# A change to a kernel

A Trainium2 kernel in Tile for eight cores. Each change is traced through the code before it is run; then its result is given, and at the end why.

## The inputs

From the reference program:

~~~python
kernel_name = 'mk_seq_preln_d1_jaxref_r8_8495e8'
~~~

The reference program's inputs, by name, type and shape, before any split over the cores:

~~~text
L0_attn_x: bfloat16 [4, 1024, 256]
L0_attn_z: bfloat16 [4, 256, 256]
L0_attn_W_bc: bfloat16 [128, 256]
L0_attn_W_dt: bfloat16 [256, 64]
L0_attn_b_dt: bfloat16 [256]
L0_attn_A_log: bfloat16 [256, 32]
L0_attn_D_param: bfloat16 [256]
L0_ffn_conv_w: bfloat16 [256, 2]
L0_ffn_Wq: bfloat16 [256, 128]
L0_ffn_Wk: bfloat16 [256, 128]
L0_ffn_Wv: bfloat16 [256, 256]
L0_ffn_Wg: bfloat16 [256, 256]
L0_ffn_router_w: bfloat16 [16, 16, 2]
L0_ffn_Wout: bfloat16 [256, 256]
~~~

## The kernel

This version passes the check below.

~~~python
import math
from contextlib import ExitStack
import concourse.bass as bass
from concourse import mybir
from concourse.libnrt import (
    PhysicalAddress,
    get_dma_mask_from_physical,
    logical_to_physical_core_id,
)
F32 = mybir.dt.float32
BF = mybir.dt.bfloat16
HF = mybir.dt.float16
OP = mybir.AluOpType
ACT = mybir.ActivationFunctionType
AX = mybir.AxisListType
ENG = mybir.EngineType
GROUPS = [list(range(8))]
EPS = 1e-5
NG = 32
KC = 6
def input_shard_spec():
    return {
        "L0_attn_x": (("core_a", "core_b"), None, None),
        "L0_attn_W_dt": ("hbm", None),
        "L0_attn_b_dt": ("hbm",),
        "L0_attn_A_log": ("hbm", None),
        "L0_attn_D_param": ("hbm",),
    }
def kernel(tc, ins, outs):
    nc = tc.nc
    V, S, G, T = nc.vector, nc.scalar, nc.gpsimd, nc.tensor
    out = outs[0]
    x = ins["L0_attn_x"]
    with ExitStack() as st:
        P = st.enter_context(tc.tile_pool(name="cst", bufs=1))
        PS = st.enter_context(tc.tile_pool(name="ps", bufs=1, space=bass.MemoryType.PSUM))
        early = st.enter_context(ExitStack())
        F = early.enter_context(tc.tile_pool(name="front", bufs=1))
        L = early.enter_context(tc.tile_pool(name="loop", bufs=3))
        psf = st.enter_context(ExitStack())
        PF = psf.enter_context(tc.tile_pool(name="psf", bufs=1, space=bass.MemoryType.PSUM))
        st.enter_context(tc.manual_schedule(engines={ENG.PE, ENG.Activation, ENG.DVE, ENG.Pool, ENG.SP}))
        def bank(i, name, dt=F32):
            return (PS if i < 4 else PF).tile([128, 512 if dt == F32 else 1024], dt, name=name, tag=f"b{i}")
        yrecv = P.tile([128, 8, 128], F32, name="yrecv")
        PIECES = ((0, 2), (2, 3), (3, 4))
        evs = [P.tile([128, 8, 256 * (b - a)], BF, name=f"ev{a}") for a, b in PIECES]
        S.preload_act_table_set("natural_log_exp_and_others")
        xb = P.tile([128, 8, 256], BF, name="xb")
        xr = x[0].rearrange("(c p) d -> p c d", p=128)
        wbc = F.tile([128, 256], BF, name="wbc")
        wdt = F.tile([128, 64], BF, name="wdt")
        alog = F.tile([128, 32], BF, name="alog")
        bdr = F.tile([128, 2, 128], BF, name="bdr")
        nc.sync.dma_start(out=wbc[:], in_=ins["L0_attn_W_bc"][:, :])
        nc.scalar.dma_start(out=wdt[:], in_=ins["L0_attn_W_dt"][:, :])
        for j in range(4):
            (nc.sync if j % 2 == 0 else nc.scalar).dma_start(
                out=xb[:, 2 * j : 2 * j + 2], in_=xr[:, 2 * j : 2 * j + 2]
            )
        nc.scalar.dma_start(
            out=bdr[:, 0], in_=ins["L0_attn_b_dt"][:].unsqueeze(0).broadcast_to([128, 128])
        )
        nc.sync.dma_start(
            out=alog[:], in_=ins["L0_attn_A_log"][:, :]
        )
        nc.sync.dma_start(
            out=bdr[:, 1], in_=ins["L0_attn_D_param"][:].unsqueeze(0).broadcast_to([128, 128])
        )
        idb = F.tile([128, 128], BF, name="idb")
        idf = P.tile([128, 128], F32, name="idf")
        zer = F.tile([128, 512], HF, name="zer")
        G.memset(zer[:], 0.0)
        for t in (idb, idf):
            G.memset(t[:], 0.0)
            G.affine_select(
                out=t[:], in_=t[:], compare_op=OP.not_equal, fill=1.0, base=0,
                pattern=[[-1, 128]], channel_multiplier=1,
            )
        eps = P.tile([128, 1], F32, name="eps")
        G.memset(eps[:], EPS)
        off = (V.partition_id() % 2) * 128
        off_g = (G.partition_id() % 2) * 128
        idh = P.tile([128, 128], HF, name="idh")
        V.tensor_copy(out=idh[:], in_=idb[:])
        ktr = [F.tile([128, 1024], HF, name=f"kt{i}") for i in range(4)]
        for t in ktr:
            G.memset(t[:, 0:1], 0.0)
        wsum = F.tile([128, 1], F32, name="wsum")
        V.tensor_reduce(out=wsum[:], in_=wbc[:], axis=AX.X, op=OP.add)
        V.tensor_scalar(out=wsum[:], in0=wsum[:], scalar1=1.0 / 256, scalar2=None, op0=OP.mult)
        wcf = F.tile([128, 256], F32, name="wcf")
        V.tensor_scalar(out=wcf[:], in0=wbc[:], scalar1=wsum[:], scalar2=None, op0=OP.subtract)
        warm = bank(7, "warm")
        def spin(n):
            for _ in range(n):
                T.matmul(warm[:], zer[:, 0:128], zer[:], start=True, stop=True)
        spin(5)
        pw = bank(6, "pw", BF)
        pc = bank(4, "pc")
        pt = bank(5, "pt")
        T.transpose(pw[0:64, 0:128], wdt[:], idb[:])
        spin(1)
        wdtT = F.tile([64, 128], F32, name="wdtT")
        V.tensor_copy(out=wdtT[:], in_=pw[0:64, 0:128])
        for k in range(2):
            T.transpose(pt[:, 128 * k : 128 * k + 128], wcf[:, 128 * k : 128 * k + 128], idf[:])
        for k in range(2):
            T.matmul(
                pc[:, 128 * k : 128 * k + 128], wcf[0:64, 128 * k : 128 * k + 128], wdtT[:],
                start=True, stop=True,
            )
        wall = F.tile([128, 2, 2, 192], HF, name="wall")
        ptv = pt[:, 0:256].rearrange("p (k n) -> p k n", k=2)[:, :, 64:128]
        pcv = pc[:, 0:256].rearrange("p (k n) -> p k n", k=2)
        S.copy(out=wall[:, 0, :, 128:192], in_=ptv)
        S.copy(out=wall[:, 0, :, 0:128], in_=pcv)
        st6 = F.tile([128, 8, 6], F32, name="st6")
        mv = F.tile([128, 8, 2], F32, name="mv")
        v8 = F.tile([128, 8], F32, name="v8")
        lv = F.tile([128, 8], F32, name="lv")
        rstd = P.tile([128, 8], F32, name="rstd")
        r2 = F.tile([128, 8], F32, name="r2")
        std = F.tile([128, 8], F32, name="std")
        nmean = F.tile([128, 8], F32, name="nmean")
        def stats(cs):
            for c in cs:
                V.bn_stats(out=st6[:, c], in_=xb[:, c])
                if c:
                    V.bn_aggr(out=mv[:, c - 1], in_=st6[:, c - 1])
        stats((0, 1, 2, 3, 4))
        V.tensor_tensor(out=wall[:, 1, :, 0:128], in0=pcv, in1=wall[:, 0, :, 0:128], op=OP.subtract)
        V.tensor_tensor(out=wall[:, 1, :, 128:192], in0=ptv, in1=wall[:, 0, :, 128:192], op=OP.subtract)
        stats((5, 6, 7))
        V.bn_aggr(out=mv[:, 7], in_=st6[:, 7])
        V.tensor_scalar(out=v8[:], in0=mv[:, :, 1], scalar1=EPS, scalar2=None, op0=OP.add)
        V.tensor_scalar(out=nmean[:], in0=mv[:, :, 0], scalar1=-1.0, scalar2=None, op0=OP.mult)
        xT = F.tile([128, 2, 1024], BF, name="xT")
        for j in range(4):
            pk = PS.tile([128, 2, 512], BF, name=f"pk{j}", tag=f"b{j}")
            for c in (2 * j, 2 * j + 1):
                for k in range(2):
                    T.transpose(
                        pk[:, k, 128 * (c % 2) : 128 * (c % 2) + 128], xb[:, c, 128 * k : 128 * k + 128], idb[:]
                    )
            S.copy(out=xT[:, :, 256 * j : 256 * j + 256], in_=pk[:, :, 0:256])
            if j == 1:
                aneg = P.tile([128, 32], F32, name="aneg")
                S.activation(aneg[:], alog[:], ACT.Exp)
                S.mul(out=aneg[:], in_=aneg[:], mul=-1.0)
        S.activation(lv[:], v8[:], ACT.Ln)
        S.activation(rstd[:], lv[:], ACT.Exp, scale=-0.5)
        S.activation(r2[:], lv[:], ACT.Exp, scale=-1.0)
        S.preload_act_table(ACT.Softplus)
        pd = [bank((4, 5, 6, 7)[i], f"pd{i}") for i in range(4)]
        def pdv(c):
            return pd[c // 2][:, 128 * (c % 2) : 128 * (c % 2) + 128]
        def by_position(o, c, lo, hi):
            n = 0
            for a in range(2):
                for k in range(2):
                    T.matmul(
                        o, xT[:, k, 128 * c : 128 * c + 128], wall[:, a, k, lo:hi],
                        start=(n == 0), stop=(n == 3), skip_group_check=True,
                    )
                    n += 1
        for c in range(8):
            by_position(pdv(c), c, 0, 128)
        bct = F.tile([128, 8, 64], F32, name="bct")
        pbc = bank(0, "pbc")
        for c in range(8):
            by_position(pbc[:, 64 * c : 64 * c + 64], c, 128, 192)
        dtT = F.tile([128, 1024], F32, name="dtT")
        zd = F.tile([128, 8, 128], F32, name="zd")
        d32 = F.tile([128, 8, 128], F32, name="d32")
        xcr = F.tile([128, 8, 128], F32, name="xcr")
        duh = F.tile([128, 8, 128], HF, name="duh")
        cth = F.tile([128, 8, 32], HF, name="cth")
        ctT = F.tile([32, 1024], HF, name="ctT")
        dBs, dCs = {}, {}
        def diag(ds, g, col, n, name):
            ds[g] = L.tile([128, n, 128], HF, name=name)
            G.affine_select(
                out=ds[g][:], in_=bct[:, 0:n, col : col + 1].broadcast_to([128, n, 128]), compare_op=OP.is_equal,
                fill=0.0, base=0, pattern=[[0, n], [-1, 128]], channel_multiplier=1,
            )
        def diag_b(g):
            diag(dBs, g, g, 8, "dB")
        def diag_c(g):
            diag(dCs, g, 32 + g, KC, "dC")
        def centre(eng, off, c):
            eng.tensor_scalar(
                out=xcr[:, c], in0=xb[:, c, bass.ds(off, 128)], scalar1=nmean[:, c : c + 1],
                scalar2=r2[:, c : c + 1], op0=OP.add, op1=OP.mult,
            )
        ptd = [bank(2 + h, f"ptd{h}") for h in range(2)]
        for h in range(2):
            for c in range(4 * h, 4 * h + 4):
                V.scalar_tensor_tensor(
                    out=zd[:, c], in0=pdv(c), scalar=rstd[:, c : c + 1], in1=bdr[:, 0],
                    op0=OP.mult, op1=OP.add,
                )
            S.activation(d32[:, 4 * h : 4 * h + 4], zd[:, 4 * h : 4 * h + 4], ACT.Softplus)
            if h == 0:
                S.copy(out=bct[:], in_=pbc[:].rearrange("p (c n) -> p c n", c=8))
            for c in range(4):
                T.transpose(ptd[h][:, 128 * c : 128 * c + 128], d32[:, 4 * h + c], idf[:])
        S.preload_act_table(ACT.Exp)
        for c in range(6):
            centre(G, off_g, c)
        diag_b(0)
        diag_b(1)
        for c in range(6, 8):
            centre(V, off, c)
        V.tensor_copy(out=cth[:], in_=bct[:, :, 32:64])
        pct = bank(1, "pct", HF)
        for c in range(8):
            T.transpose(pct[0:32, 128 * c : 128 * c + 128], cth[:, c], idh[:])
        for h in range(2):
            cs = slice(4 * h, 4 * h + 4)
            V.tensor_tensor(out=duh[:, cs], in0=d32[:, cs], in1=xcr[:, cs], op=OP.mult)
        V.tensor_copy(out=ctT[:], in_=pct[0:32, :])
        psf.close()
        psw = st.enter_context(ExitStack())
        PW = psw.enter_context(
            tc.tile_pool(name="psw", bufs=2, space=bass.MemoryType.PSUM, reuse_waits="tile")
        )
        cbs, ats, wps, zs, kTs = {}, {}, {}, {}, {}
        def load_c(g):
            a = 128 * KC if g < NG - 1 else 0
            cbs[g] = L.tile([128, 1024 - a], HF, name="cb" if a else "cl", bufs=4 if a else 1)
            nc.sync.dma_start(
                out=cbs[g][:], in_=ctT[g : g + 1, a:1024].unsqueeze(1).broadcast_to([1, 128, 1024 - a])
            )
        def decay(g):
            ats[g] = L.tile([128, 1024], HF, name="at")
            S.activation(ats[g][:], dtT[:], ACT.Exp, scale=aneg[:, g : g + 1])
        def inject(g):
            wps[g] = PW.tile([128, 1024], F32, name="wp")
            for c in range(8):
                T.matmul(
                    wps[g][:, 128 * c : 128 * c + 128], duh[:, c], dBs[g][:, c], start=True, stop=True,
                    skip_group_check=True,
                )
        def scan(g):
            V.tensor_tensor_scan(
                out=ktr[g % 4][:, 1:1024], data0=wps[g][:, 0:1023], data1=ats[g][:, 1:1024], initial=0.0,
                op0=OP.add, op1=OP.mult,
            )
        def scan_half(g, h):
            k, a, b = ktr[g % 4], 512 * h, 512 * h + 512
            V.tensor_tensor_scan(
                out=k[:, max(a, 1) : b], data0=wps[g][:, max(a, 1) - 1 : b - 1], data1=ats[g][:, max(a, 1) : b],
                initial=k[:, a - 1 : a] if h else 0.0, op0=OP.add, op1=OP.mult,
            )
        def turn(g):
            pk = bank(2 + g % 2, f"kT{g}", HF)
            k = ktr[g % 4]
            for c in range(KC):
                T.transpose(pk[:, 128 * c : 128 * c + 128], k[:, 128 * c : 128 * c + 128], idh[:])
            kTs[g] = L.tile([128, KC, 128], HF, name="kTs")
            S.copy(out=kTs[g][:].rearrange("p c d -> p (c d)"), in_=pk[:, 0 : 128 * KC])
        def sums_turned(g):
            for c in range(KC):
                T.matmul(
                    yp[c // 4][:, 128 * (c % 4) : 128 * (c % 4) + 128], dCs[g][:, c], kTs[g][:, c],
                    start=False, stop=False, skip_group_check=True,
                )
        def read(g):
            a = 128 * KC
            zs[g] = L.tile([128, 1024], HF, name="z")
            (V if g % 2 == 0 else G).tensor_tensor(
                out=zs[g][:, a:1024], in0=ktr[g % 4][:, a:1024], in1=cbs[g][:], op=OP.mult
            )
        def sums(g, cs):
            for c in cs:
                T.matmul(
                    yp[c // 4][:, 128 * (c % 4) : 128 * (c % 4) + 128], zs[g][:, 128 * c : 128 * c + 128], idh[:],
                    start=False, stop=(g == NG - 1), skip_group_check=True,
                )
        load_c(0)
        load_c(1)
        load_c(2)
        inject(0)
        ats[0] = L.tile([128, 1024], HF, name="at")
        for h in range(2):
            S.activation(ats[0][:, 512 * h : 512 * h + 512], ptd[h][:], ACT.Exp, scale=aneg[:, 0:1])
        for h in range(2):
            S.copy(out=dtT[:, 512 * h : 512 * h + 512], in_=ptd[h][:])
        scan(0)
        decay(1)
        off_s = (S.partition_id() % 2) * 128
        inject(1)
        yp = [bank(r, f"yp{r}") for r in range(2)]
        for r in range(2):
            T.matmul(yp[r][:], zer[:, 0:128], zer[:], start=True, stop=False, skip_group_check=True)
        xce = F.tile([128, 8, 128], F32, name="xce")
        due = F.tile([128, 8, 128], F32, name="due")
        xst = F.tile([128, 8, 128], F32, name="xst")
        gbc = F.tile([128, 8, 32], F32, name="gbc")
        gt_ = F.tile([128, 8], F32, name="gt_")
        def own(step):
            if step == 0:
                pass
            elif step == 1:
                V.tensor_tensor(out=gbc[:], in0=bct[:, :, 0:32], in1=bct[:, :, 32:64], op=OP.mult)
                V.tensor_reduce(out=gt_[:], in_=gbc[:], axis=AX.X, op=OP.add)
                V.tensor_tensor(out=std[:], in0=v8[:], in1=rstd[:], op=OP.mult)
            elif 2 <= step < 6:
                cs = slice(2 * step - 4, 2 * step - 2)
                G.tensor_tensor(out=due[:, cs], in0=d32[:, cs], in1=xcr[:, cs], op=OP.mult)
            elif 6 <= step < 10:
                for c in (2 * step - 12, 2 * step - 11):
                    S.mul(out=due[:, c], in_=due[:, c], mul=gt_[:, c : c + 1])
                    S.mul(out=xce[:, c], in_=xcr[:, c], mul=v8[:, c : c + 1])
            elif 10 <= step < 14:
                cs = slice(2 * step - 20, 2 * step - 18)
                G.tensor_tensor(
                    out=xce[:, cs], in0=xce[:, cs], in1=bdr[:, 1].unsqueeze(1).broadcast_to([128, 2, 128]),
                    op=OP.mult,
                )
                for c in (2 * step - 20, 2 * step - 19):
                    S.mul(out=xst[:, c], in_=xb[:, c, bass.ds(off_s, 128)], mul=std[:, c : c + 1])
            elif 14 <= step < 22:
                c = step - 14
                sl = slice(128 * (c % 4), 128 * (c % 4) + 128)
                for t in (due, xce, xst):
                    T.matmul(yp[c // 4][:, sl], idf[:], t[:, c], start=False, stop=False, skip_group_check=True)
        wk = P.tile([128, 2, 128], BF, name="wk")
        wv = P.tile([128, 2, 256], BF, name="wv")
        wq = P.tile([128, 2, 128], BF, name="wq")
        wg = P.tile([128, 2, 256], BF, name="wg")
        wo = P.tile([128, 2, 256], BF, name="wo")
        rw = P.tile([128, 256, 2], BF, name="rw")
        cwb = P.tile([128, 2, 2], BF, name="cwb")
        cwf = P.tile([128, 2, 2], F32, name="cwf")
        wgp = P.tile([128, 2, 16, 16], BF, name="wgp")
        wkr = P.tile([128, 4, 2, 128], HF, name="wkr")
        wkl = P.tile([128, 4, 2, 128], HF, name="wkl")
        rc = P.tile([128, 3, 64, 4], F32, name="rc")
        rs = P.tile([128, 3, 64, 4], F32, name="rs")
        xr_ = P.tile([128, 3, 32, 2, 4], F32, name="xr_")
        mask = P.tile([128, 4, 4, 16], F32, name="mask")
        def wload(t, key):
            nc.sync.dma_start(out=t[:], in_=ins[key][:, :].rearrange("(k p) n -> p k n", p=128))
        def load_ffn_a():
            wload(wk, "L0_ffn_Wk")
            wload(wv, "L0_ffn_Wv")
            nc.sync.dma_start(
                out=rw[:].rearrange("p d r -> p (d r)"),
                in_=ins["L0_ffn_router_w"][:, :, :].flatten().unsqueeze(0).broadcast_to([128, 512]),
            )
            nc.sync.dma_start(out=cwb[:], in_=ins["L0_ffn_conv_w"][:, :].rearrange("(k p) r -> p k r", p=128))
        def load_ffn_b():
            wload(wq, "L0_ffn_Wq")
            wload(wg, "L0_ffn_Wg")
            wop = ins["L0_ffn_Wout"][:, :].rearrange("(h e) n -> e h n", e=16)
            for k in range(2):
                nc.sync.dma_start(out=wo[:, k], in_=wop[8 * k : 8 * k + 8])
        def prep_steps():
            S.copy(out=cwf[:], in_=cwb[:])
            yield
            S.copy(out=wkr[:, 0], in_=wk[:])
            yield
            for k in range(2):
                S.copy(out=wgp[:, k], in_=wg[:, k].rearrange("p (h e) -> p e h", e=16))
                yield
            wk3 = wk[:].rearrange("p k (h i) -> p (k h) i", i=4)
            for dl in range(3):
                for i in range(4):
                    ang = (dl + 1) / 10000.0 ** (i / 4.0)
                    S.mul(out=rc[:, dl, :, i], in_=wk3[:, :, i], mul=math.cos(ang))
                    yield
                    S.mul(out=rs[:, dl, :, i], in_=wk3[:, :, i], mul=math.sin(ang))
                    yield
        prep = prep_steps()
        for g in range(NG):
            if 3 <= g + 3 < NG:
                load_c(g + 3)
            if 0 < g < NG - 1:
                scan(g)
            if g:
                turn(g - 1)
            if g + 2 < NG:
                decay(g + 2)
            if g:
                read(g - 1)
            if g + 2 < NG:
                diag_b(g + 2)
            if g < NG - 1:
                diag_c(g)
            if 2 <= g + 1 < NG:
                inject(g + 1)
            own(g)
            if g:
                sums_turned(g - 1)
                sums(g - 1, range(KC, 8))
            if g == 2:
                load_ffn_a()
            if g == 4:
                load_ffn_b()
            if g == 11:
                cc = st.enter_context(
                    tc.collective(replica_groups=GROUPS, shared_outs=[yrecv[:]] + [e[:] for e in evs], sems=4)
                )
            if g >= 12:
                for _ in range(2):
                    next(prep, None)
        last = NG - 1
        z = zs[last] = L.tile([128, 1024], HF, name="z")
        def read_last(eng, a, b):
            eng.tensor_tensor(out=z[:, a:b], in0=ktr[last % 4][:, a:b], in1=cbs[last][:, a:b], op=OP.mult)
        scan_half(last, 0)
        read_last(G, 0, 384)
        read_last(V, 384, 512)
        scan_half(last, 1)
        read_last(V, 512, 1024)
        S.preload_act_table_set("natural_log_exp_and_others")
        ysend = P.tile([128, 8, 128], F32, name="ysend")
        for h in range(2):
            sums(last, range(4 * h, 4 * h + 4))
            for c in range(4 * h, 4 * h + 4):
                o_, i_ = ysend[:, c], yp[h][:, 128 * (c % 4) : 128 * (c % 4) + 128]
                if c in (4, 5, 6):
                    V.tensor_scalar(out=o_, in0=i_, scalar1=rstd[:, c : c + 1], scalar2=None, op0=OP.mult)
                else:
                    S.mul(out=o_, in_=i_, mul=rstd[:, c : c + 1])
        inc = cc.remote_dma_broadcast_einops(
            yrecv[:], ysend[:], remote_sem=cc.sems[0], rearrange="R P S F -> S P R F"
        )
        cc.wait_inc(cc.sems[0], inc, acquire=[yrecv[:]])
        x1 = yrecv[:].rearrange("p (l f) d -> p l (f d)", l=4)
        early.close()
        psw.close()
        PF = st.enter_context(tc.tile_pool(name="psz", bufs=1, space=bass.MemoryType.PSUM, reuse_waits="tile"))
        Q = st.enter_context(tc.tile_pool(name="tail", bufs=1, reuse_waits="tile"))
        kb = [bank(4 + l, f"kb{l}") for l in range(4)]
        def spin2(n, o=None):
            for _ in range(n):
                T.matmul((o or kb[3])[:], idh[:], wv[:].rearrange("p k n -> p (k n)"), start=True, stop=True)
        spin2(24)
        for _ in prep:
            pass
        def rotate(dl):
            c4 = rc[:, dl].rearrange("p (h r) i -> p h r i", r=2)
            s4 = rs[:, dl].rearrange("p (h r) i -> p h r i", r=2)
            G.tensor_tensor(out=xr_[:, dl, :, 0], in0=c4[:, :, 0], in1=s4[:, :, 1], op=OP.add)
            G.tensor_tensor(out=xr_[:, dl, :, 1], in0=c4[:, :, 1], in1=s4[:, :, 0], op=OP.subtract)
            xf = xr_[:, dl].rearrange("p h r i -> p (h r i)")
            hf = wkr[:, dl + 1].rearrange("p k n -> p (k n)")
            S.copy(out=hf, in_=xf)
            G.tensor_tensor(out=wkl[:, dl + 1].rearrange("p k n -> p (k n)"), in0=xf, in1=hf, op=OP.subtract)
        rotate(0)
        rotate(1)
        rd = Q.tile([128, 256], F32, name="rd")
        V.tensor_tensor(out=rd[:], in0=rw[:, :, 0], in1=rw[:, :, 1], op=OP.subtract)
        wvr = Q.tile([128, 2, 256], F32, name="wvr")
        V.tensor_tensor(out=wvr[:], in0=wv[:], in1=rd[:].unsqueeze(1).broadcast_to([128, 2, 256]), op=OP.mult)
        wdf = Q.tile([128, 2, 16], F32, name="wdf")
        wvm = Q.tile([128, 32], F32, name="wvm")
        wv3 = wv[:].rearrange("p k (h e) -> p (k h) e", e=16)
        V.tensor_reduce(out=wvm[:], in_=wv3, axis=AX.X, op=OP.add)
        V.tensor_reduce(
            out=wdf[:].rearrange("p k h -> p (k h)"),
            in_=wvr[:].rearrange("p k (h e) -> p (k h) e", e=16), axis=AX.X, op=OP.add,
        )
        V.tensor_scalar(out=wvm[:], in0=wvm[:], scalar1=1.0 / 16, scalar2=None, op0=OP.mult)
        wd = Q.tile([128, 2, 16], HF, name="wd")
        V.tensor_copy(out=wd[:], in_=wdf[:])
        wvc = Q.tile([128, 2, 16, 16], HF, name="wvc")
        for k in range(2):
            V.tensor_tensor(
                out=wvc[:, k].rearrange("p e h -> p h e"), in0=wv3[:, 16 * k : 16 * k + 16],
                in1=wvm[:, 16 * k : 16 * k + 16].unsqueeze(2).broadcast_to([128, 16, 16]), op=OP.subtract,
            )
        s26 = Q.tile([128, 4, 6], F32, name="s26")
        mv2 = Q.tile([128, 4, 2], F32, name="mv2")
        rs2 = Q.tile([128, 4], F32, name="rs2")
        for l in range(4):
            V.bn_stats(out=s26[:, l], in_=x1[:, l])
            if l:
                V.bn_aggr(out=mv2[:, l - 1], in_=s26[:, l - 1])
        V.bn_aggr(out=mv2[:, 3], in_=s26[:, 3])
        lv2 = Q.tile([128, 4], F32, name="lv2")
        S.activation(lv2[:], mv2[:, :, 1], ACT.Ln, bias=eps[:])
        S.activation(rs2[:], lv2[:], ACT.Exp, scale=-0.5)
        xn = Q.tile([128, 4, 256], F32, name="xn")
        for l in range(4):
            V.tensor_scalar(
                out=xn[:, l], in0=x1[:, l], scalar1=mv2[:, l, 0:1], scalar2=rs2[:, l : l + 1],
                op0=OP.subtract, op1=OP.mult,
            )
        S.preload_act_table(ACT.Silu)
        G.memset(mask[:], 0.0)
        for l in range(4):
            G.memset(mask[:, l, 0 : l + 1], 1.0)
        m0 = Q.tile([128, 2, 384], F32, name="m0")
        xcv = Q.tile([128, 2, 512], F32, name="xcv")
        xs = Q.tile([128, 2, 512], F32, name="xs")
        xsT = Q.tile([128, 2, 2, 512], HF, name="xsT")
        px = [bank(k, f"px{k}") for k in range(2)]
        for l in range(4):
            for k in range(2):
                T.transpose(
                    px[k][:, 128 * l : 128 * l + 128], xn[:, l, 128 * k : 128 * k + 128], idf[:]
                )
        spin2(12)
        S.mul(out=m0[:, 0], in_=px[0][:, 0:384], mul=cwf[:, 0, 0:1])
        S.mul(out=xcv[:, 0, 0:128], in_=px[0][:, 0:128], mul=cwf[:, 0, 1:2])
        for o_, i_, tap in ((m0[:, 1], px[1][:, 0:384], 0), (xcv[:, 1, 0:128], px[1][:, 0:128], 1)):
            V.tensor_scalar(out=o_, in0=i_, scalar1=cwf[:, 1, tap : tap + 1], scalar2=None, op0=OP.mult)
        for k in range(2):
            V.scalar_tensor_tensor(
                out=xcv[:, k, 128:512], in0=px[k][:, 128:512], scalar=cwf[:, k, 1:2], in1=m0[:, k],
                op0=OP.mult, op1=OP.add,
            )
        for k in range(2):
            S.activation(xsT[:, 0, k], xcv[:, k], ACT.Silu)
        for k in range(2):
            S.activation(xs[:, k], xcv[:, k], ACT.Silu)
            V.tensor_tensor(out=xsT[:, 1, k], in0=xs[:, k], in1=xsT[:, 0, k], op=OP.subtract)
        rotate(2)
        def proj(o, l, *terms, first=True, last=True):
            n, end = 0, 2 * len(terms) - 1
            for a, w_ in terms:
                for k in range(2):
                    T.matmul(
                        o, xsT[:, a, k, 128 * l : 128 * l + 128], w_(k), start=(first and n == 0),
                        stop=(last and n == end), skip_group_check=True,
                    )
                    n += 1
        def keys(l, m, part):
            dl = l - m
            hi = lambda k: wkr[:, dl, k]
            terms = [[(0, hi)], [(1, hi)]]
            if dl:
                terms[0].append((0, lambda k: wkl[:, dl, k]))
            proj(kb[l][:, 128 * m : 128 * m + 128], m, *terms[part], first=part == 0 and m == 0, last=part == 1)
        pdl = bank(3, "pdl")[:, 0:64]
        pq = bank(2, "pq")
        pv = [bank(i, f"pv{i}") for i in range(2)]
        for l in range(4):
            proj(pdl[:, 16 * l : 16 * l + 16], l, (0, lambda k: wd[:, k]))
        for l in range(4):
            proj(
                pv[l // 2][:, 256 * (l % 2) : 256 * (l % 2) + 256], l,
                (0, lambda k: wvc[:, k].rearrange("p e h -> p (e h)")),
            )
        for part in range(2):
            for l in range(4):
                proj(
                    pq[:, 128 * l : 128 * l + 128], l, (part, lambda k: wq[:, k]), first=part == l == 0,
                    last=part == 1,
                )
            for l in range(2):
                for m in range(l + 1):
                    keys(l, m, part)
        for l in range(2, 4):
            for m in range(l + 1):
                for part in range(2):
                    keys(l, m, part)
        q = Q.tile([128, 4, 128], F32, name="q")
        th = Q.tile([128, 64], F32, name="th")
        vv = Q.tile([128, 4, 256], HF, name="vv")
        sg = Q.tile([128, 4, 256], HF, name="sg")
        S.activation(th[:], pdl, ACT.Abs)
        S.activation(th[:], th[:], ACT.Tanh, scale=0.5)
        S.activation(q[:].rearrange("p l d -> p (l d)"), pq[:], ACT.Silu)
        for i in range(2):
            S.copy(out=vv[:, 2 * i : 2 * i + 2].rearrange("p l d -> p (l d)"), in_=pv[i][:])
        rt = Q.tile([128, 4, 16], F32, name="rt")
        eq = Q.tile([128, 4, 4, 16], F32, name="eq")
        cnt = Q.tile([128, 4, 16], F32, name="cnt")
        inv = Q.tile([128, 4, 16], F32, name="inv")
        ws = Q.tile([128, 4, 16], F32, name="ws")
        ew = Q.tile([128, 4, 4, 16], F32, name="ew")
        V.tensor_scalar(out=rt[:].rearrange("p l h -> p (l h)"), in0=pdl, scalar1=0.0, scalar2=None, op0=OP.is_ge)
        V.tensor_tensor(
            out=eq[:], in0=rt[:].unsqueeze(1).broadcast_to([128, 4, 4, 16]),
            in1=rt[:].unsqueeze(2).broadcast_to([128, 4, 4, 16]), op=OP.is_equal,
        )
        G.tensor_tensor(out=eq[:], in0=eq[:], in1=mask[:], op=OP.mult)
        G.tensor_tensor(out=cnt[:], in0=eq[:, :, 0], in1=eq[:, :, 1], op=OP.add)
        G.tensor_tensor(out=inv[:], in0=eq[:, :, 2], in1=eq[:, :, 3], op=OP.add)
        G.tensor_tensor(out=cnt[:], in0=cnt[:], in1=inv[:], op=OP.add)
        prod = Q.tile([128, 4, 4, 128], F32, name="prod")
        qk = Q.tile([128, 4, 4, 16], F32, name="qk")
        wgt = Q.tile([128, 4, 4, 16], HF, name="wgt")
        wvt = Q.tile([128, 10, 16, 16], HF, name="wvt")
        sq = Q.tile([128, 4, 256], F32, name="sq")
        var = Q.tile([128, 4, 16], F32, name="var")
        rso = Q.tile([128, 4, 16], HF, name="rso")
        grs = Q.tile([128, 4, 16, 16], HF, name="grs")
        gt = Q.tile([128, 4, 256], HF, name="gt")
        gT = Q.tile([128, 4, 2, 128], HF, name="gT")
        fin = Q.tile([128, 1024], BF, name="fin")
        po = {}
        def scores(l):
            n = l + 1
            V.tensor_tensor(
                out=prod[:, l, 0:n], in0=kb[l][:, 0 : 128 * n].rearrange("p (m d) -> p m d", d=128),
                in1=q[:, l : l + 1].broadcast_to([128, n, 128]), op=OP.mult,
            )
            V.tensor_reduce(
                out=qk[:, l, 0:n].rearrange("p m h -> p (m h)"),
                in_=prod[:, l, 0:n].rearrange("p m (h e) -> p (m h) e", e=8), axis=AX.X, op=OP.add,
            )
        def mix(l):
            n = l + 1
            b0 = l * (l + 1) // 2
            V.scalar_tensor_tensor(
                out=wgt[:, l, 0:n], in0=qk[:, l, 0:n], scalar=0.5 * 8.0 ** -0.5, in1=ew[:, l, 0:n],
                op0=OP.mult, op1=OP.mult,
            )
            V.tensor_tensor(
                out=wvt[:, b0 : b0 + n],
                in0=vv[:, 0:n].rearrange("p m (e h) -> p m e h", h=16),
                in1=wgt[:, l, 0:n].unsqueeze(2).broadcast_to([128, n, 16, 16]), op=OP.mult,
            )
            po[l] = bank((0, 1, 4, 5)[l], f"po{l}")[:, 0:256]
            for m in range(n):
                T.matmul(
                    po[l], idh[:], wvt[:, b0 + m].rearrange("p e h -> p (e h)"), start=(m == 0), stop=(m == l),
                    skip_group_check=True,
                )
        def square(l):
            S.activation(sq[:, l], po[l], ACT.Square, scale=0.25)
        def variance(l):
            V.tensor_reduce(
                out=var[:, l], in_=sq[:, l].rearrange("p (e h) -> p h e", h=16), axis=AX.X, op=OP.add
            )
        lv3 = Q.tile([128, 4, 16], F32, name="lv3")
        def norm(a, b):
            sl = slice(a, b)
            S.activation(lv3[:, sl], var[:, sl], ACT.Ln, bias=eps[:])
            S.activation(rso[:, sl], lv3[:, sl], ACT.Exp, scale=-0.5)
        def gate(l):
            V.tensor_tensor(
                out=grs[:, l], in0=sg[:, l].rearrange("p (e h) -> p e h", h=16),
                in1=rso[:, l].unsqueeze(1).broadcast_to([128, 16, 16]), op=OP.mult,
            )
            V.tensor_tensor(
                out=gt[:, l], in0=po[l], in1=grs[:, l].rearrange("p e h -> p (e h)"), op=OP.mult,
            )
        def send(i):
            a, b = PIECES[i]
            for arm in tc.SwitchCoreId([ENG.Pool, ENG.SP]):
                me = arm.logical % 8
                cores = [logical_to_physical_core_id(arm.logical - me + r, arm.node_id_4) for r in range(8)]
                to = PhysicalAddress.from_phys(cores[0], node_id=arm.node_id_4)
                masks = [get_dma_mask_from_physical(c, cores[0]) for c in cores]
                if me:
                    cc.remote_dma(
                        evs[i][:, me], fin[:, 256 * a : 256 * b], remote_sem=cc.sems[1 + i], pid=to.pnc,
                        routing_id=to.rid, dma_engine_mask=masks[me],
                    )
                else:
                    for l in range(a, b):
                        nc.sync.dma_start(out=out[l, 0:128], in_=fin[:, 256 * l : 256 * l + 256])
                    cc.wait_inc(
                        cc.sems[1 + i], sum(m.bit_count() for m in masks[1:]), acquire=[evs[i][:]]
                    )
                    for l in range(a, b):
                        nc.sync.dma_start(
                            out=out[l, 128:1024].rearrange("(c p) d -> p c d", p=128),
                            in_=evs[i][:, 1:8, 256 * (l - a) : 256 * (l - a) + 256],
                        )
        pg = [bank(2 + i, f"pg{i}") for i in range(2)]
        for l in range(4):
            proj(
                pg[l // 2][:, 256 * (l % 2) : 256 * (l % 2) + 256], l,
                (0, lambda k: wgp[:, k].rearrange("p e h -> p (e h)")),
            )
        for i in range(2):
            S.activation(sg[:, 2 * i : 2 * i + 2].rearrange("p l d -> p (l d)"), pg[i][:], ACT.Silu)
        scores(0)
        V.reciprocal(out=inv[:], in_=cnt[:])
        V.scalar_tensor_tensor(
            out=ws[:], in0=th[:].rearrange("p (l h) -> p l h", l=4), scalar=1.0, in1=inv[:], op0=OP.add, op1=OP.mult
        )
        G.tensor_tensor(
            out=ew[:], in0=eq[:], in1=ws[:].unsqueeze(2).broadcast_to([128, 4, 4, 16]), op=OP.mult
        )
        scores(1)
        def flip(l0, n, b1):
            pgt = bank(b1, f"pgt{l0}", HF)
            for l in range(l0, l0 + n):
                for k in range(2):
                    c0 = 256 * (l - l0) + 128 * k
                    T.transpose(pgt[:, c0 : c0 + 128], gt[:, l, 128 * k : 128 * k + 128], idh[:])
            S.copy(out=gT[:, l0 : l0 + n].rearrange("p l k t -> p (l k t)"), in_=pgt[:, 0 : 256 * n])
        def project(l0, n, b2):
            pf = bank(b2, f"pf{l0}")
            for l in range(l0, l0 + n):
                for k in range(2):
                    T.matmul(
                        pf[:, 256 * (l - l0) : 256 * (l - l0) + 256], gT[:, l, k], wo[:, k], start=(k == 0),
                        stop=(k == 1), skip_group_check=True,
                    )
            return pf
        def add(l0, n, pf):
            V.tensor_tensor(
                out=fin[:, 256 * l0 : 256 * (l0 + n)], in0=pf[:, 0 : 256 * n],
                in1=x1[:, l0 : l0 + n].rearrange("p l d -> p (l d)"), op=OP.add,
            )
        warm2 = bank(3, "warm2")
        scores(2)
        mix(0)
        square(0)
        mix(1)
        square(1)
        spin2(7, warm2)
        S.preload_act_table_set("natural_log_exp_and_others")
        scores(3)
        variance(0)
        variance(1)
        norm(0, 2)
        mix(2)
        square(2)
        gate(0)
        gate(1)
        flip(0, 2, 6)
        pf = project(0, 2, 7)
        mix(3)
        variance(2)
        norm(2, 3)
        square(3)
        add(0, 2, pf)
        send(0)
        gate(2)
        variance(3)
        norm(3, 4)
        flip(2, 1, 2)
        gate(3)
        flip(3, 1, 3)
        pf2 = project(2, 1, 0)
        pf3 = project(3, 1, 1)
        add(2, 1, pf2)
        send(1)
        add(3, 1, pf3)
        send(2)
~~~

## The check

Each version is built for the chip and then run in the instruction-level simulator with its race detector on. The run must end, and the outputs must be finite and agree with the reference within bounds. A version can fail by a data race, a semaphore race, a deadlock, NaN or inf, wrong values, a read of memory that it has not written, or a refusal by the build. The simulator fills memory that was never written with NaN and refuses most reads of bytes that still belong to an earlier tile. Tile gives a tile its slot at its first write; tiles of one tag take their slots in the order in which the code first writes them, while other ready work may be reordered; a deadlock over slots is found when the kernel is built.

## Change 1, to the kernel above

~~~diff
--- before.py
+++ after.py
@@ -476,15 +476,16 @@
         s26 = Q.tile([128, 4, 6], F32, name="s26")
         mv2 = Q.tile([128, 4, 2], F32, name="mv2")
         rs2 = Q.tile([128, 4], F32, name="rs2")
-        for l in range(4):
-            V.bn_stats(out=s26[:, l], in_=x1[:, l])
-            if l:
-                V.bn_aggr(out=mv2[:, l - 1], in_=s26[:, l - 1])
-        V.bn_aggr(out=mv2[:, 3], in_=s26[:, 3])
         lv2 = Q.tile([128, 4], F32, name="lv2")
-        S.activation(lv2[:], mv2[:, :, 1], ACT.Ln, bias=eps[:])
-        S.activation(rs2[:], lv2[:], ACT.Exp, scale=-0.5)
         xn = Q.tile([128, 4, 256], F32, name="xn")
+        for h in range(2):
+            sl = slice(2 * h, 2 * h + 2)
+            for l in (2 * h, 2 * h + 1):
+                V.bn_stats(out=s26[:, l], in_=x1[:, l])
+            for l in (2 * h, 2 * h + 1):
+                V.bn_aggr(out=mv2[:, l], in_=s26[:, l])
+            S.activation(lv2[:, sl], mv2[:, sl, 1], ACT.Ln, bias=eps[:])
+            S.activation(rs2[:, sl], lv2[:, sl], ACT.Exp, scale=-0.5)
         for l in range(4):
             V.tensor_scalar(
                 out=xn[:, l], in0=x1[:, l], scalar1=mv2[:, l, 0:1], scalar2=rs2[:, l : l + 1],
@@ -518,7 +519,6 @@
             S.activation(xsT[:, 0, k], xcv[:, k], ACT.Silu)
         for k in range(2):
             S.activation(xs[:, k], xcv[:, k], ACT.Silu)
-            V.tensor_tensor(out=xsT[:, 1, k], in0=xs[:, k], in1=xsT[:, 0, k], op=OP.subtract)
         rotate(2)
         def proj(o, l, *terms, first=True, last=True):
             n, end = 0, 2 * len(terms) - 1
@@ -541,11 +541,10 @@
         pv = [bank(i, f"pv{i}") for i in range(2)]
         for l in range(4):
             proj(pdl[:, 16 * l : 16 * l + 16], l, (0, lambda k: wd[:, k]))
-        for l in range(4):
-            proj(
-                pv[l // 2][:, 256 * (l % 2) : 256 * (l % 2) + 256], l,
-                (0, lambda k: wvc[:, k].rearrange("p e h -> p (e h)")),
-            )
+        rt = Q.tile([128, 4, 16], F32, name="rt")
+        V.tensor_scalar(out=rt[:].rearrange("p l h -> p (l h)"), in0=pdl, scalar1=0.0, scalar2=None, op0=OP.is_ge)
+        for k in range(2):
+            V.tensor_tensor(out=xsT[:, 1, k], in0=xs[:, k], in1=xsT[:, 0, k], op=OP.subtract)
         for part in range(2):
             for l in range(4):
                 proj(
@@ -555,26 +554,34 @@
             for l in range(2):
                 for m in range(l + 1):
                     keys(l, m, part)
-        for l in range(2, 4):
-            for m in range(l + 1):
-                for part in range(2):
-                    keys(l, m, part)
+        for l in range(4):
+            proj(
+                pv[l // 2][:, 256 * (l % 2) : 256 * (l % 2) + 256], l,
+                (0, lambda k: wvc[:, k].rearrange("p e h -> p (e h)")),
+            )
+        pg = [bank(2 + i, f"pg{i}") for i in range(2)]
+        for l in (2, None, 3):
+            if l is None:
+                for g in range(4):
+                    proj(
+                        pg[g // 2][:, 256 * (g % 2) : 256 * (g % 2) + 256], g,
+                        (0, lambda k: wgp[:, k].rearrange("p e h -> p (e h)")),
+                    )
+            else:
+                for m in range(l + 1):
+                    for part in range(2):
+                        keys(l, m, part)
         q = Q.tile([128, 4, 128], F32, name="q")
         th = Q.tile([128, 64], F32, name="th")
         vv = Q.tile([128, 4, 256], HF, name="vv")
         sg = Q.tile([128, 4, 256], HF, name="sg")
-        S.activation(th[:], pdl, ACT.Abs)
-        S.activation(th[:], th[:], ACT.Tanh, scale=0.5)
-        S.activation(q[:].rearrange("p l d -> p (l d)"), pq[:], ACT.Silu)
-        for i in range(2):
-            S.copy(out=vv[:, 2 * i : 2 * i + 2].rearrange("p l d -> p (l d)"), in_=pv[i][:])
-        rt = Q.tile([128, 4, 16], F32, name="rt")
         eq = Q.tile([128, 4, 4, 16], F32, name="eq")
         cnt = Q.tile([128, 4, 16], F32, name="cnt")
         inv = Q.tile([128, 4, 16], F32, name="inv")
         ws = Q.tile([128, 4, 16], F32, name="ws")
         ew = Q.tile([128, 4, 4, 16], F32, name="ew")
-        V.tensor_scalar(out=rt[:].rearrange("p l h -> p (l h)"), in0=pdl, scalar1=0.0, scalar2=None, op0=OP.is_ge)
+        S.activation(th[:], pdl, ACT.Abs)
+        S.activation(th[:], th[:], ACT.Tanh, scale=0.5)
         V.tensor_tensor(
             out=eq[:], in0=rt[:].unsqueeze(1).broadcast_to([128, 4, 4, 16]),
             in1=rt[:].unsqueeze(2).broadcast_to([128, 4, 4, 16]), op=OP.is_equal,
@@ -583,12 +590,17 @@
         G.tensor_tensor(out=cnt[:], in0=eq[:, :, 0], in1=eq[:, :, 1], op=OP.add)
         G.tensor_tensor(out=inv[:], in0=eq[:, :, 2], in1=eq[:, :, 3], op=OP.add)
         G.tensor_tensor(out=cnt[:], in0=cnt[:], in1=inv[:], op=OP.add)
+        S.activation(q[:].rearrange("p l d -> p (l d)"), pq[:], ACT.Silu)
+        for i in range(2):
+            S.copy(out=vv[:, 2 * i : 2 * i + 2].rearrange("p l d -> p (l d)"), in_=pv[i][:])
+        for i in range(2):
+            S.activation(sg[:, 2 * i : 2 * i + 2].rearrange("p l d -> p (l d)"), pg[i][:], ACT.Silu)
+        S.preload_act_table_set("natural_log_exp_and_others")
         prod = Q.tile([128, 4, 4, 128], F32, name="prod")
         qk = Q.tile([128, 4, 4, 16], F32, name="qk")
         wgt = Q.tile([128, 4, 4, 16], HF, name="wgt")
         wvt = Q.tile([128, 10, 16, 16], HF, name="wvt")
-        sq = Q.tile([128, 4, 256], F32, name="sq")
-        var = Q.tile([128, 4, 16], F32, name="var")
+        sq = Q.tile([128, 4, 256], BF, name="sq")
         rso = Q.tile([128, 4, 16], HF, name="rso")
         grs = Q.tile([128, 4, 16, 16], HF, name="grs")
         gt = Q.tile([128, 4, 256], HF, name="gt")
@@ -625,10 +637,16 @@
                 )
         def square(l):
             S.activation(sq[:, l], po[l], ACT.Square, scale=0.25)
+        idn = Q.tile([128, 128], BF, name="idn")
+        G.tensor_copy(out=idn[:], in_=idh[:])
+        warm2 = bank(3, "warm2")
+        var = bank(2, "var")[:, 0:64].rearrange("p (l h) -> p l h", l=4)
         def variance(l):
-            V.tensor_reduce(
-                out=var[:, l], in_=sq[:, l].rearrange("p (e h) -> p h e", h=16), axis=AX.X, op=OP.add
-            )
+            for e in range(16):
+                T.matmul(
+                    var[:, l], idn[:], sq[:, l, 16 * e : 16 * e + 16], start=(e == 0), stop=(e == 15),
+                    skip_group_check=True,
+                )
         lv3 = Q.tile([128, 4, 16], F32, name="lv3")
         def norm(a, b):
             sl = slice(a, b)
@@ -665,23 +683,6 @@
                             out=out[l, 128:1024].rearrange("(c p) d -> p c d", p=128),
                             in_=evs[i][:, 1:8, 256 * (l - a) : 256 * (l - a) + 256],
                         )
-        pg = [bank(2 + i, f"pg{i}") for i in range(2)]
-        for l in range(4):
-            proj(
-                pg[l // 2][:, 256 * (l % 2) : 256 * (l % 2) + 256], l,
-                (0, lambda k: wgp[:, k].rearrange("p e h -> p (e h)")),
-            )
-        for i in range(2):
-            S.activation(sg[:, 2 * i : 2 * i + 2].rearrange("p l d -> p (l d)"), pg[i][:], ACT.Silu)
-        scores(0)
-        V.reciprocal(out=inv[:], in_=cnt[:])
-        V.scalar_tensor_tensor(
-            out=ws[:], in0=th[:].rearrange("p (l h) -> p l h", l=4), scalar=1.0, in1=inv[:], op0=OP.add, op1=OP.mult
-        )
-        G.tensor_tensor(
-            out=ew[:], in0=eq[:], in1=ws[:].unsqueeze(2).broadcast_to([128, 4, 4, 16]), op=OP.mult
-        )
-        scores(1)
         def flip(l0, n, b1):
             pgt = bank(b1, f"pgt{l0}", HF)
             for l in range(l0, l0 + n):
@@ -703,36 +704,42 @@
                 out=fin[:, 256 * l0 : 256 * (l0 + n)], in0=pf[:, 0 : 256 * n],
                 in1=x1[:, l0 : l0 + n].rearrange("p l d -> p (l d)"), op=OP.add,
             )
-        warm2 = bank(3, "warm2")
+        scores(0)
+        scores(1)
+        V.reciprocal(out=inv[:], in_=cnt[:])
+        V.scalar_tensor_tensor(
+            out=ws[:], in0=th[:].rearrange("p (l h) -> p l h", l=4), scalar=1.0, in1=inv[:], op0=OP.add, op1=OP.mult
+        )
+        G.tensor_tensor(
+            out=ew[:], in0=eq[:], in1=ws[:].unsqueeze(2).broadcast_to([128, 4, 4, 16]), op=OP.mult
+        )
         scores(2)
         mix(0)
         square(0)
+        variance(0)
         mix(1)
         square(1)
-        spin2(7, warm2)
-        S.preload_act_table_set("natural_log_exp_and_others")
+        variance(1)
         scores(3)
-        variance(0)
-        variance(1)
         norm(0, 2)
         mix(2)
         square(2)
+        variance(2)
         gate(0)
         gate(1)
         flip(0, 2, 6)
         pf = project(0, 2, 7)
         mix(3)
-        variance(2)
         norm(2, 3)
         square(3)
+        variance(3)
         add(0, 2, pf)
         send(0)
         gate(2)
-        variance(3)
         norm(3, 4)
-        flip(2, 1, 2)
+        flip(2, 1, 3)
         gate(3)
-        flip(3, 1, 3)
+        flip(3, 1, 6)
         pf2 = project(2, 1, 0)
         pf3 = project(3, 1, 1)
         add(2, 1, pf2)
~~~

### Trace

1. Hunks in order.
 - Statistics: `bn_stats`/`bn_aggr`/Ln/Exp now run in two halves through `sl` over `s26`, `mv2`, `lv2`, `rs2`.
 - The `xsT[:, 1, k]` subtraction moves below the `pdl` projections, after a new place for `rt`.
 - `pv` matmuls (banks 0, 1) move behind `pq` and keys 0 and 1. `pg` (banks 2, 3) now sits between keys(2) and keys(3).
 - `Abs`, `Tanh`, q `Silu`, the `vv` copies, the `sg` Silus and the table preload are reordered.
 - `sq` becomes BF; `var` becomes a 64-column view of bank 2; `idn` is new; `variance` becomes 16 matmuls.
 - Tail: `scores` and `variance` move, `spin2(7, warm2)` is removed, and the flips go to bank 3 (l=2) and bank 6 (l=3).

2. Statistics. For h=0, `sl` is 0:2: stats 0 and 1, aggr 0 and 1, then Ln reads `mv2[:, 0:2, 1]` and Exp writes `rs2[:, 0:2]`. For h=1 it is 2:4. All four columns of `mv2` and `rs2` exist before the `xn` loop. The Ln/Exp set was loaded before `ysend`, and Silu is preloaded only afterwards. `norm` has its own `sl`. No value changes.

3. Who writes `xsT[:, 1]` before its first read? The `pdl` terms use index 0 only, written by `S.activation(xsT[:, 0, k], ...)`. The first read of index 1 is `part == 1` of `pq`, after both subtractions. On DVE, `rt` now stands in front of them and waits for the `pdl` matmuls; those need `wd` and `xsT[:, 0]`, both earlier. PE in part 0 needs only index 0, so DVE and PE form no loop.

4. Bank 2 at `pg`. The code writes `pg[0]` on bank 2 while the reader of `pq`, `S.activation(q..., pq[:], ACT.Silu)`, is printed later. Is that a stale overwrite or a slot deadlock? The tag `b2` has one slot, and release of `pq` depends on all its accessors, so the first `pg[0]` matmul waits for that Silu. ACT reaches it after `Abs` and `Tanh` (which need `pdl`), and it needs only the `pq` matmuls, which precede `pg` on PE. Nothing on ACT before it needs `pg` or keys(3). Bank 3 is similar: `pg[1]` waits for `rt` on DVE and `Abs` on ACT, both fed by `pdl` alone. The waits run one way: PE to ACT/DVE, then back to a later PE instruction.

5. Can the builder take a release whose reader is printed after the new tile's write? `load_c(g + 3)` at g=1 writes the fifth `cb` tile with `bufs=4`; the slot it takes belongs to `cbs[0]`, whose `read(0)` is printed later in that iteration. That is the same form, and the rule that a slot is taken at the first write while other ready work proceeds covers both.

6. Accumulation in the moved groups. Each `pv` and `pg` call has `first` and `last` true, with two matmuls (k=0, 1) to 256 columns. The second group in a bank clears its flags, but the first is complete and its data stays; the Trainium skill's PSUM page says a first matmul clears bits, not data. For keys(3), part 0 with m=0 starts bank 7; m=1..3 find cleared bits and overwrite, then add. keys(2) likewise in bank 6. Moving `pg` between them touches other banks.

7. ACT tables. After the last Silu on `sg`, the preload brings in the Ln/Exp set. Everything after it is `Square`, `Ln`, `Exp` and copies. `Square` after that same preload already occurred with `square(2)`. `Abs` and `Tanh` keep their place after the Silus on `xs`, as in the first version. This closes.

8. `variance` operands. `sq` is [128, 4, 256] BF, `idn` is BF, copied on Pool from `idh` in SBUF; 0 and 1 are exact. `po` columns are ordered (e h), so `sq[:, l, 16 * e : 16 * e + 16]` is the 16 heads for one e, and `var[:, l]` has 16 columns. Sixteen matmuls with the identity sum over e: the old reduction `(e h) -> p h e` over e. The scale 0.25 squared gives the mean. The accumulation is fp32 in PSUM; only the squares are rounded to BF, roughly 0.2 percent each, then averaged over 16 and halved by the inverse root. `fin` is BF itself, so this is below or near the output rounding.

9. Bank 2 for `var`. Order of first writes on `b2`: `pq`, `pg0`, `var`. variance(0) waits for the `sg` Silu on `pg[0]`, which ACT issues before `square(0)`. Groups l=0..3 run one after another; each start clears bits over the bank without losing finished columns. Never-written columns 64:512 are not read; `norm` reads `var[:, sl]` only for slices completed: (0,2) after variance 0 and 1, (2,3) after 2, (3,4) after 3.

10. Do PE's writes to `var[:, 2]` collide with ACT's Ln reading `var[:, 0:2]`? Both are in one tile and one bank, so they are serialized in traced order: norm(0, 2), then variance(2); norm(2, 3), then variance(3). ACT issues norm(0, 2) before square(2), and variance(2) needs square(2), so the added waits agree with the data order.

11. The tail on each engine. PE: mix0, var0, mix1, var1, mix2, var2, flip(0), project(0), mix3, var3, flip(2), flip(3), projects. ACT: square0, square1, norm(0,2), square2, the flip copy, norm(2,3), square3, norm(3,4), the copies. DVE: scores 0, 1, the weights, scores 2, mix 0 and 1, scores 3, mix 2, gates 0 and 1, mix 3, add, gate 2, gate 3, the last two adds. flip(0) needs gates 0 and 1, which need norm(0,2), which needs var1: earlier on PE. square3 needs mix3, after project(0), which needs the flip copy: earlier on ACT. No cycle.

12. Banks in the tail. mix(2) and mix(3) take 4 and 5 after scores(0) and scores(1). flip(0) takes 6 after scores(2); project(0) takes 7 after scores(3). flip(2) takes 3 after the `sg` read of `pg[1]`; flip(3) takes 6 again after the copy of `pgt0`, issued earlier on ACT. Projects 2 and 3 take 0 and 1 after gates 0 and 1. `warm2` is never written, so it never claims the slot of bank 3.

13. Remaining names: `rt`, `sg`, `inv`, `ew` and `idn` are each written before use. Pool touches no PSUM: `eq`, `cnt`, `inv`, `mask`, `idh` and `idn` are SBUF. SBUF grows by 256 bytes for `idn` and shrinks by 2 KiB for `sq`, besides the old `var`.

14. Weighing: no fault was found. The riskiest new access is the `pg[0]` write on bank 2 ahead of the printed read of `pq`; the single slot of tag `b2`, with the q Silu free of any need of `pg`, closes it. Second is the shared bank of `var`, closed by the ordering within one tile. A small doubt stays on the unused `warm2` and on the BF rounding of `sq`. The forecast is a pass.

Verdict before the run: it passes the check (chance of passing: 85 in 100).

### Result

The version passed the check.

## Why change 1 passed

A near version read memory that it had not written, or went out of bounds:

~~~text
concourse.bass_interp.WorkerFailure: Worker process crashed during simulation: 1 (exit code 1), 2 (exit code 1), 3 (exit code 1), 4 (exit code 1), 5 (exit code 1), 6 (exit code 1), 7 (exit code 1), 8 (exit code 1)
Worker 1 raised RuntimeError: Attempt to read data for sbuf tensor xsT_1771 (id: 271) accessed memory that's potentially conflicting with
- dtT_313 (line 173, id: 39)
(The other workers' errors are in this exception's `raised`, and on stderr.)
~~~

From that version to this one:

~~~diff
--- before.py
+++ after.py
@@ -542,4 +542,8 @@
         for l in range(4):
             proj(pdl[:, 16 * l : 16 * l + 16], l, (0, lambda k: wd[:, k]))
+        rt = Q.tile([128, 4, 16], F32, name="rt")
+        V.tensor_scalar(out=rt[:].rearrange("p l h -> p (l h)"), in0=pdl, scalar1=0.0, scalar2=None, op0=OP.is_ge)
+        for k in range(2):
+            V.tensor_tensor(out=xsT[:, 1, k], in0=xs[:, k], in1=xsT[:, 0, k], op=OP.subtract)
         for part in range(2):
             for l in range(4):
@@ -572,5 +576,4 @@
         vv = Q.tile([128, 4, 256], HF, name="vv")
         sg = Q.tile([128, 4, 256], HF, name="sg")
-        rt = Q.tile([128, 4, 16], F32, name="rt")
         eq = Q.tile([128, 4, 4, 16], F32, name="eq")
         cnt = Q.tile([128, 4, 16], F32, name="cnt")
@@ -578,9 +581,6 @@
         ws = Q.tile([128, 4, 16], F32, name="ws")
         ew = Q.tile([128, 4, 4, 16], F32, name="ew")
-        V.tensor_scalar(out=rt[:].rearrange("p l h -> p (l h)"), in0=pdl, scalar1=0.0, scalar2=None, op0=OP.is_ge)
         S.activation(th[:], pdl, ACT.Abs)
         S.activation(th[:], th[:], ACT.Tanh, scale=0.5)
-        for k in range(2):
-            V.tensor_tensor(out=xsT[:, 1, k], in0=xs[:, k], in1=xsT[:, 0, k], op=OP.subtract)
         V.tensor_tensor(
             out=eq[:], in0=rt[:].unsqueeze(1).broadcast_to([128, 4, 4, 16]),
~~~

The riskiest move is the delayed write of `xsT[:, 1, k]`, the residual half of the split operand. Tile derives dependencies from the order in which the code traces accesses, so a read printed before its writer gets no wait on it.

The first reads of index 1 come in `for part in range(2)`: with `part` = 1, `(part, lambda k: wq[:, k])` in `pq`, and `[(1, hi)]` in `keys` for l = 0 and 1. In this version both `V.tensor_tensor(out=xsT[:, 1, k], in0=xs[:, k], in1=xsT[:, 0, k], op=OP.subtract)` stand before that loop, after `rt`. The `pdl` projections above them use index 0 only, so they lose nothing.

The near version differs only by printing `rt` later, in front of `Abs`, and the two subtractions later still, behind `Tanh`. There the `part` = 1 matmuls were traced while only index 0 of `xsT` had been written. The message names a read of `xsT_1771` whose bytes may conflict with `dtT_313`; `dtT` lived in the pool `F`, which `early.close()` ended. That the reader was such a matmul is likely, since the message names no instruction.

The deciding rule is the stated check, which refuses a read of bytes still held by an earlier tile. A chip run of the near version, not run, would likely use leftover data as the residual.

The trace in hindsight. Step 3 decided it: it asked who writes `xsT[:, 1]` before its first read, placed that read at `part == 1` of `pq`, and found both subtractions ahead of it. The near version's failure is that very question answered the other way. Step 3 also checked that putting `rt` in front of the subtractions on DVE makes no cycle with PE. The doubts left open in step 14 are settled for the simulator by the pass; it settles nothing about the chip. Step 5 leaned on an analogy with the `cb` tiles for a slot whose reader is printed after the next tile's first write; the build accepted that form.

To carry over. When a write is moved later past matmuls that read slices of the same tile, find the first printed read of each slice: under Tile a writer printed after it does not order it, and a slice not yet written may hold a closed pool's bytes.
